# A change to a kernel

A Trainium2 kernel in raw Bass. Each change is traced through the code before it is run; then its result is given, and at the end why.

## The inputs

The reference program's inputs, by name, type and shape:

~~~text
L0_attn_x: float32 [4, 2048, 256]
L0_attn_rkv_w: float32 [1536, 256]
L0_attn_out_w: float32 [256, 512]
L0_attn_time_decay: float32 [256]
L0_attn_time_first: float32 [256]
L0_attn_time_decay_rev: float32 [256]
L0_attn_time_first_rev: float32 [256]
L0_ffn_gate_w: float32 [32, 256]
L0_ffn_gate_b: float32 [32]
L0_ffn_w1: float32 [32, 257, 1024]
L0_ffn_w2: float32 [32, 1025, 256]
L1_attn_wq: float32 [256, 256]
L1_attn_wk: float32 [256, 256]
L1_attn_wv: float32 [256, 256]
L1_ffn_router_prob: float32 [4, 512, 4]
L1_ffn_norm_w: float32 [256]
L1_ffn_norm_b: float32 [256]
L1_ffn_q_w: float32 [256, 256]
L1_ffn_q_b: float32 [256]
L1_ffn_k_w: float32 [256, 256]
L1_ffn_k_b: float32 [256]
L1_ffn_v_w: float32 [256, 256]
L1_ffn_v_b: float32 [256]
L1_ffn_o_w: float32 [256, 256]
L1_ffn_o_b: float32 [256]
~~~

## The kernel

This version passes the check below. Parts that the changes do not touch are left out, as marked.

~~~python
from contextlib import ExitStack
import concourse.bass as bass
from concourse import mybir
F32 = mybir.dt.float32
F32R = mybir.dt.float32r
ALU = mybir.AluOpType
ACT = mybir.ActivationFunctionType
AX_X = mybir.AxisListType.X
P = 128
B, T, D = 4, 2048, 256
TOK = B * T
GT = 512
J = GT // P
NG = TOK // GT
CC = D // P
EPS = 1e-5
def wait(eng, sem, value, step=None):
    if isinstance(value, int):
        if value > 0:
            eng.wait_ge(sem, value)
        return
    eng.wait_ge(sem, value)
    if step is not None:
        eng.sem_inc(step, 1)
# ... lines 25 to 37 left out
    def __init__(self, eng, sem, per_round, step=None):
        self.eng, self.sem, self.per, self.step = eng, sem, per_round, step
# ... lines 40 to 48 left out
    def link(self, ins, apart=False):
# ... lines 50 to 60 left out
    def sb(self, name, shape, dt=F32):
        return self.ctx.enter_context(self.nc.sbuf_tensor(f"{self.tag}_{name}", shape, dt))
    def ps(self, name, shape, dt=F32):
        return self.ctx.enter_context(self.nc.psum_tensor(f"{self.tag}_{name}", shape, dt))
    def sem(self, name):
        self.sems.append(self.nc.alloc_semaphore(name=f"{self.tag}_{name}"))
        return self.sems[-1]
def group(v, g):
    if isinstance(g, int):
        return v[g]
    n = len(v.shape)
    axes = " ".join("abcdef"[:n - 1])
    return v[bass.ds(g, 1)].rearrange(f"o {axes} -> (o a) {' '.join('abcdef'[1:n - 1])}")
def tokens(ap):
    return ap.rearrange("(g j p) n -> g p j n", j=J, p=P)
def held(ap):
    return ap.rearrange("(g p j) n -> g p j n", j=J, p=P)
# ... lines 78 to 80 left out
        ins = nc.vector.bn_stats(stats[:, j, :], src[:, j, :])
    ch.link(ins, apart=True)
    for j in range(J):
        ins = nc.vector.bn_aggr(mv[:, j, :], stats[:, j, :])
# ... lines 85 to 90 left out
        ins = nc.vector.tensor_scalar(dst[:, j, :], src[:, j, :], mv[:, j, 0:1], rstd[:, j:j + 1],
                                      ALU.subtract, ALU.mult)
    return ins
def phase_norm_x(nc, x_v, ident_d, xnT_d):
    NX = 4
    with ExitStack() as ctx:
        m = Mem(nc, ctx, "nx")
        X = [m.sb(f"X{u}", [P, J, D]) for u in range(NX)]
        XN, XT = ([m.sb(f"XN{u}", [P, J, D]) for u in range(2)], [m.sb(f"XT{u}", [P, CC, GT]) for u in range(3)])
# ... lines 100 to 104 left out
        ident = m.sb("ident", [P, P])
        PT = [m.ps(f"PT{u}", [P, CC, GT]) for u in range(2)]
        x_ld = [m.sem(f"x_ld{u}") for u in range(NX)]
        t_st = [m.sem(f"t_st{u}") for u in range(3)]
        const_ld, half_set, stat, var, eps, rs, xn_done, turned, xt = (m.sem(n) for n in (
# ... lines 110 to 196 left out
def phase_attention(nc, tag, H, DH, scale, qk_d, v_d, out_d, ident_d, units=None):
    N = len(units) if units else B * H
    NBLK = T // P
    W = 512
    NCH = T // W
    NQ = 3 * DH
# ... lines 203 to 269 left out
    with ExitStack() as ctx:
# ... lines 271 to 280 left out
        ident = m.sb("ident", [P, P])
        if TWO:
            O = [m.sb(f"O{u}", [P, NBLK, DH]) for u in range(2)]
            REC = [m.sb(f"REC{u}", [P, W // P, NCH]) for u in range(2)]
            FO = [m.sb(f"FO{u}", [P, W]) for u in range(2)]
        else:
# ... lines 287 to 289 left out
            O = [m.sb(f"O{u}", [P, W]) for u in range(2)]
# ... lines 291 to 307 left out
        def set_ones(eng, u):
            for h in HALVES:
                lo = (h + NQ) // 32 * 32
# ... lines 311 to 419 left out
        def _(pool):
# ... lines 421 to 440 left out
            def add(it, i, kb):
# ... lines 442 to 680 left out
def phase_wkv(nc, xnT_d, wT_d, decay_d, first_d, ident_d, ycat_d):
# ... lines 682 to 685 left out
    with ExitStack() as ctx:
# ... lines 687 to 690 left out
        XT = [m.sb(f"XT{u}", [P, CC, T]) for u in range(2)]
# ... lines 692 to 695 left out
        ident = m.sb("ident", [P, P])
# ... lines 697 to 703 left out
        stored, x_ld = ([m.sem(f"{q}{u}") for u in range(2)] for q in ("stored", "x_ld"))
# ... lines 705 to 743 left out
        def _(pe):
            pe.wait_ge(const_ld, 64)
            def project(b, n):
# ... lines 747 to 750 left out
                for q, free in enumerate((dd, v_got, r_got)):
                    row = (dr * 3 + ROW[q]) * D + h * P
                    wait(pe, free, g)
                    for tt in range(TC // 512):
                        t0 = span(dr, c) + tt * 512
# ... lines 756 to 779 left out
        def _(act):
# ... lines 781 to 784 left out
            def weights(b, n):
# ... lines 786 to 789 left out
                nc.scalar.activation(timed(V[s][:, :], dr), PQ[1][:, :], ACT.Copy).then_inc(v_got, 1)
# ... lines 791 to 798 left out
                nc.scalar.activation(E1[s][:, :], DL[s][:, :], ACT.Relu, bias=pc[:, j:j + 1]).then_inc(relu, 1)
# ... lines 800 to 821 left out
        def _(pool):
            for g in range(B * NU):
# ... lines 824 to 828 left out
                nc.gpsimd.tensor_tensor(EV[s][:, :], E2S[s][:, :], V[s][:, :], ALU.mult).then_inc(pv, 1)
                wait(pool, n_put, g - 1)
                wait(pool, ex, 4 * g + 3)
                nc.gpsimd.tensor_tensor(T2[s][:, :], E2[s][:, :], V[s][:, :], ALU.mult).then_inc(pv, 1)
        @block.vector
        def _(dve):
            dve.wait_ge(const_ld, 64)
            dve.wait_ge(w_exp, 1)
            nc.vector.tensor_scalar(w[:, :], w[:, :], -1.0, None, ALU.mult).then_inc(w_ready, 1)
# ... lines 838 to 840 left out
            nc.vector.tensor_tensor(pc[:, :], w[:, :], u_[:, :], ALU.add).then_inc(w_ready, 1)
# ... lines 842 to 867 left out
            def sums(b, n):
# ... lines 869 to 871 left out
                nc.vector.tensor_tensor_scan(NUM[s][:, 1:TC + 1], E1S[s][:, :], EV[s][:, :], NUM[s][:, 0:1],
                                             ALU.mult, ALU.add).then_inc(num_done, 1)
                wait(dve, ex, 4 * g + 4)
                nc.vector.tensor_tensor_scan(DEN[s][:, 1:TC + 1], E1S[s][:, :], E2S[s][:, :], DEN[s][:, 0:1],
                                             ALU.mult, ALU.add).then_inc(den_done, 1)
                wait(dve, n_put, g - 1)
                wait(dve, num_done, g + 1)
                nc.vector.tensor_tensor(T1[s][:, :], E1[s][:, :], NUM[s][:, 0:TC], ALU.mult).then_inc(t1_done, 1)
# ... lines 880 to 882 left out
                nc.vector.tensor_tensor(PD[s][:, :], E1[s][:, :], DEN[s][:, 0:TC], ALU.mult).then_inc(t3_done, 1)
# ... lines 884 to 887 left out
            def denominator(b, n):
                s, g = n % 2, NU * b + n
                wait(dve, t3_done, g + 1)
                nc.vector.tensor_tensor(PD[s][:, :], PD[s][:, :], E2[s][:, :], ALU.add).then_inc(d_done, 1)
                wait(dve, er_min, g + 1)
                wait(dve, d_done, g + 1)
                nc.vector.scalar_tensor_tensor(out=PD[s][:, :], in0=ER[s][:, :], scalar=1.0, in1=PD[s][:, :],
                                               op0=ALU.add, op1=ALU.mult).then_inc(p_done, 1)
            def result(b, n):
# ... lines 897 to 901 left out
                nc.vector.tensor_tensor(timed(Y[s][:, :], dr), NP[:, :], G[s][:, :], ALU.mult).then_inc(y_done, 1)
# ... lines 903 to 916 left out
            denominator(*last)
            result(*last)
EXPERTS = 32
HEADS1, DH1 = 16, 16
HEADS2, DH2 = 8, 32
# ... lines 922 to 934 stand in the diff
        ST0, ST1 = (m.sb(q, [P, J, 6]) for q in ("ST0", "ST1"))
        MV0, MV1 = (m.sb(q, [P, J, 2]) for q in ("MV0", "MV1"))
        VE0, VE1, RS0, RS1, nhalf = (m.sb(q, [P, J]) for q in ("VE0", "VE1", "RS0", "RS1", "nhalf"))
        ident = m.sb("ident", [P, P])
        GW = m.sb("GW", [P, CC, EXPERTS])
        GB = m.sb("GB", [B * EXPERTS, 1])
        PA = [m.ps(f"PA{u}", [P, J, D]) for u in range(2)]
        PT = m.ps("PT", [P, CC, GT])
        PG = m.ps("PG", [B * EXPERTS, GT])
        const_ld, ow_ld, half_set, o_stat, o_var, o_cent, a_done, stat0, stat1, var0, var1, eps0, eps1, rs0, rs1 = (
            m.sem(n) for n in ("const_ld", "ow_ld", "half_set", "o_stat", "o_var", "o_cent", "a_done", "stat0",
                               "stat1", "var0", "var1", "eps0", "eps1", "rs0", "rs1"))
        x_sum, xn_done, half_turned, turned, xt, gated, logits = (m.sem(n) for n in (
            "x_sum", "xn_done", "half_turned", "turned", "xt", "gated", "logits"))
# ... lines 949 to 970 stand in the diff
            for dst, ap in ((ident[:, :], ident_d), (GW[:, :, :], gw_d.rearrange("(c p) n -> p c n", p=P))):
                sp.dma_start(dst, ap).then_inc(const_ld, 16)
            for b in range(B):
                sp.dma_start(GB[b * EXPERTS:(b + 1) * EXPERTS, :], gb_d).then_inc(const_ld, 16)
# ... lines 975 to 981 left out
            for u in range(NX):
                sp.wait_ge(x_st[u], 16 * len(range(u, NGR, NX)))
        @block.gpsimd
        def _(pool):
            nc.gpsimd.memset(nhalf[:, :], -0.5).then_inc(half_set, 1)
            pool.wait_ge(half_set, 1)
            def scale0(g):
                wait(pool, var0, g + 1)
                nc.gpsimd.tensor_scalar(VE0[:, :], MV0[:, :, 1], EPS, None, ALU.add).then_inc(eps0, 1)
                wait(pool, eps0, g + 1)
                nc.gpsimd.tensor_tensor(RS0[:, :], VE0[:, :], nhalf[:, :], ALU.pow).then_inc(rs0, 1)
            def scale1(g):
                wait(pool, var1, g + 1)
                nc.gpsimd.tensor_scalar(VE1[:, :], MV1[:, :, 1], EPS, None, ALU.add).then_inc(eps1, 1)
                wait(pool, eps1, g + 1)
                nc.gpsimd.tensor_tensor(RS1[:, :], VE1[:, :], nhalf[:, :], ALU.pow).then_inc(rs1, 1)
# ... lines 998 to 1003 left out
        def _(pe):
            def source(g):
                u = g % 2
                wait(pe, a_ld[u], 16 * (g // 2 + 1))
                wait(pe, x_sum, g - 1)
                for j in range(J):
                    for q in range(NC):
                        ins = nc.tensor.matmul(PA[u][:, j, :], A[u][:, q, j * P:(j + 1) * P], OC[:, q, :],
                                               start=(q == 0), stop=(q == NC - 1))
                ins.then_inc(a_done, 1)
            def turn(g):
                wait(pe, xn_done, g + 1)
                for c in range(CC):
# ... lines 1017 to 1044 stand in the diff
                for c in range(CC):
                    if c < CC - 1:
# ... lines 1047 to 1065 stand in the diff
                wait(dve, a_done, g + 1)
                for j in range(J):
                    ins = nc.vector.bn_stats(ST0[:, j, :], PA[g % 2][:, j, :])
                ins.then_inc(stat0, 1)
                wait(dve, stat0, g + 1)
                for j in range(J):
                    ins = nc.vector.bn_aggr(MV0[:, j, :], ST0[:, j, :])
                ins.then_inc(var0, 1)
            def add(g):
                u = g % NX
                wait(dve, rs0, g + 1)
                wait(dve, x_ld[u], 16 * (g // NX + 1))
                for j in range(J):
                    ins = nc.vector.scalar_tensor_tensor(out=X[u][:, j, :], in0=PA[g % 2][:, j, :],
                                                         scalar=RS0[:, j:j + 1], in1=X[u][:, j, :],
                                                         op0=ALU.mult, op1=ALU.add)
                ins.then_inc(x_sum, 1)
            def stats_x(g):
                wait(dve, x_sum, g + 1)
                for j in range(J):
                    ins = nc.vector.bn_stats(ST1[:, j, :], X[g % NX][:, j, :])
                ins.then_inc(stat1, 1)
                wait(dve, stat1, g + 1)
                for j in range(J):
                    ins = nc.vector.bn_aggr(MV1[:, j, :], ST1[:, j, :])
                ins.then_inc(var1, 1)
# ... lines 1092 to 1098 stand in the diff
            for q in range(NC):
                ins = nc.vector.bn_stats(OST[:, q, :], OW[:, q, :])
            ins.then_inc(o_stat, 1)
            dve.wait_ge(o_stat, 1)
            for q in range(NC):
                ins = nc.vector.bn_aggr(OMV[:, q, :], OST[:, q, :])
            ins.then_inc(o_var, 1)
            dve.wait_ge(o_var, 1)
            for q in range(NC):
                ins = nc.vector.tensor_scalar(OC[:, q, :], OW[:, q, :], OMV[:, q, 0:1], None, ALU.subtract)
            ins.then_inc(o_cent, 1)
            stats_a(0)
            for g in range(NGR):
                add(g)
                stats_x(g)
                normed(g)
                if g + 1 < NGR:
                    stats_a(g + 1)
def phase_sliced(nc, ao_d, x_d, xnew_d, scales, ident_d, w_d, bias_d, nw_d, nb_d, qk_d, v_d):
    E4 = T // GT
    NGR = B * E4
    H, DH = HEADS2, DH2
    NX = 3
    tag = "r6"
    with ExitStack() as ctx:
        m = Mem(nc, ctx, tag)
        A = [m.sb(f"A{u}", [P, J, D]) for u in range(NX)]
        X = [m.sb(f"X{u}", [P, J, D]) for u in range(NX)]
        XS, XI = ([m.sb(f"{q}{u}", [P, J, D]) for u in range(2)] for q in ("XS", "XI"))
        XT = [m.sb(f"XT{u}", [P, CC, GT]) for u in range(2)]
        ST0, ST1 = (m.sb(q, [P, J, 6]) for q in ("ST0", "ST1"))
        MV0, MV1 = (m.sb(q, [P, J, 2]) for q in ("MV0", "MV1"))
        VE0, RS0 = (m.sb(q, [P, J]) for q in ("VE0", "RS0"))
# ... lines 1132 to 1134 left out
        ident = m.sb("ident", [P, P])
# ... lines 1136 to 1140 left out
        BCE = m.sb("BCE", [P, E4, 2 * CC])
# ... lines 1142 to 1145 left out
        PT = m.ps("PT", [P, CC, GT])
        PO = [m.ps(f"PO{a}", [P, CC, GT]) for a in range(2)]
        PV = m.ps("PV", [P, J, D])
        const_ld, half_set, stat0, stat1, var0, var1, eps0, eps1, rs0, rs1 = (m.sem(n) for n in (
            "const_ld", "half_set", "stat0", "stat1", "var0", "var1", "eps0", "eps1", "rs0", "rs1"))
        nb0_done, x_sum, xs_done, xi_done, turned, xt, proj, vproj = (m.sem(n) for n in (
# ... lines 1152 to 1154 left out
        a_ld, x_ld = ([m.sem(f"{n}{u}") for u in range(NX)] for n in ("a_ld", "x_ld"))
        xs_st, l_st = ([m.sem(f"{n}{u}") for u in range(2)] for n in ("xs_st", "l_st"))
        block = ctx.enter_context(nc.Block())
        def rows(e):
# ... lines 1159 to 1164 left out
        def _(sp):
            def load(g):
                b, e = divmod(g, E4)
                u = g % NX
                wait(sp, x_sum, g - NX + 1)
                sp.dma_start(A[u][:, :, :], ao_d[b][:, e * J:(e + 1) * J, :]).then_inc(a_ld[u], 16)
                wait(sp, xi_done, g - NX + 1)
                wait(sp, xs_done, g - NX + 1)
                sp.dma_start(X[u][:, :, :], group(held(x_d), g)).then_inc(x_ld[u], 16)
            def store(g):
                u = g % 2
                wait(sp, xs_done, g + 1)
                sp.dma_start(group(held(xnew_d), g), XS[u][:, :, :]).then_inc(xs_st[u], 16)
# ... lines 1178 to 1193 left out
            sp.dma_start(ident[:, :], ident_d).then_inc(const_ld, 16)
# ... lines 1195 to 1211 left out
        def _(pool):
            nc.gpsimd.memset(nhalf[:, :, :], -0.5).then_inc(half_set, 1)
            pool.wait_ge(half_set, 1)
            def scale0(g):
                wait(pool, var0, g + 1)
                nc.gpsimd.tensor_scalar(VE0[:, :], MV0[:, :, 1], EPS, None, ALU.add).then_inc(eps0, 1)
                wait(pool, eps0, g + 1)
                nc.gpsimd.tensor_tensor(RS0[:, :], VE0[:, :], nhalf[:, 0, :], ALU.pow).then_inc(rs0, 1)
            def scale1(g):
                wait(pool, var1, g + 1)
                nc.gpsimd.tensor_scalar(VE1[:, 0, :], MV1[:, :, 1], 1.0 + EPS, EPS * EPS, ALU.mult,
                                        ALU.add).then_inc(eps1, 1)
                nc.gpsimd.tensor_scalar(VE1[:, 1, :], MV1[:, :, 1], EPS, None, ALU.add).then_inc(eps1, 1)
                wait(pool, eps1, 2 * g + 2)
                nc.gpsimd.tensor_tensor(scales[:, g, :, :], VE1[:, :, :], nhalf[:, :, :], ALU.pow).then_inc(rs1, 1)
# ... lines 1227 to 1232 left out
        def _(pe):
# ... lines 1234 to 1246 left out
            def turn(g):
                wait(pe, xi_done, g + 1)
                wait(pe, xt, g)
# ... lines 1250 to 1253 left out
                ins.then_inc(turned, 1)
            def project(g):
                e, u = g % E4, g % 2
                ks = rows(e)
                wait(pe, xt, g + 1)
# ... lines 1259 to 1261 left out
                for a in range(2):
                    wait(pe, lo_done, so_far(g - 1, CC * a + (CC if a else len(rows((g - 1) % E4))) - 1))
                    for h in range(CC if a else len(ks)):
                        for c, k in enumerate(ks):
                            lo = a * D + h * P
# ... lines 1267 to 1279 left out
        def _(act):
            def shifted(g):
                u = g % 2
                wait(act, x_sum, g + 1)
                wait(act, nb0_done, g + 1)
                wait(act, xs_st[u], 16 * (g // 2))
                for j in range(J):
                    ins = nc.scalar.activation(XS[u][:, j, :], X[g % NX][:, j, :], ACT.Identity,
                                               bias=NB0[u][:, j:j + 1])
                ins.then_inc(xs_done, 1)
            def copy_turned(g):
                wait(act, turned, g + 1)
                wait(act, vproj, g - 1)
                nc.scalar.activation(XT[g % 2][:, :, :], PT[:, :, :], ACT.Copy).then_inc(xt, 1)
            def high(g):
                e, u = g % E4, g % 2
                wait(act, l_st[u], 80 * (g // 2))
                for a in range(2):
                    wait(act, proj, 2 * g + a + 1)
                    for c in range(CC if a else len(rows(e))):
                        q = a * CC + c
                        nc.scalar.activation(HI[u][:, q, :], PO[a][:, c, :], ACT.Identity,
                                             bias=BCE[:, e, q:q + 1]).then_inc(hi_done, 1)
# ... lines 1303 to 1308 left out
        def _(dve):
            def stats_a(g):
                wait(dve, a_ld[g % NX], 16 * (g // NX + 1))
                for j in range(J):
                    ins = nc.vector.bn_stats(ST0[:, j, :], A[g % NX][:, j, :])
                ins.then_inc(stat0, 1)
                wait(dve, stat0, g + 1)
                for j in range(J):
                    ins = nc.vector.bn_aggr(MV0[:, j, :], ST0[:, j, :])
                ins.then_inc(var0, 1)
            def add(g):
                u = g % NX
                wait(dve, rs0, g + 1)
                wait(dve, x_ld[u], 16 * (g // NX + 1))
# ... lines 1323 to 1325 left out
                ins.then_inc(x_sum, 1)
                wait(dve, xs_done, g - 1)
                nc.vector.scalar_tensor_tensor(out=NB0[g % 2][:, :], in0=MV0[:, :, 0], scalar=-1.0, in1=RS0[:, :],
                                               op0=ALU.mult, op1=ALU.mult).then_inc(nb0_done, 1)
            def stats_x(g):
                wait(dve, x_sum, g + 1)
                for j in range(J):
                    ins = nc.vector.bn_stats(ST1[:, j, :], X[g % NX][:, j, :])
                ins.then_inc(stat1, 1)
                wait(dve, stat1, g + 1)
                for j in range(J):
                    ins = nc.vector.bn_aggr(MV1[:, j, :], ST1[:, j, :])
                ins.then_inc(var1, 1)
            def inner(g):
                u = g % 2
                wait(dve, rs1, g + 1)
                wait(dve, turned, g - 1)
# ... lines 1343 to 1355 left out
            def values(g):
# ... lines 1357 to 1359 left out
                nc.vector.tensor_tensor(VB[u][:, :, :, :], PV[:, :, :].rearrange("p j (h d) -> p h j d", d=DH),
                                        bv, ALU.add).then_inc(v_done, 1)
            stats_a(0)
# ... lines 1363 to 1365 left out
            for c in range(CC):
                nc.vector.tensor_scalar(WS[:, c, :], WQ[:, c, :], NW[:, c:c + 1], None, ALU.mult).then_inc(w_scaled, 1)
            for g in range(NGR):
                add(g)
                stats_x(g)
                if g + 1 < NGR:
                    stats_a(g + 1)
                inner(g)
                if g == 0:
                    dve.wait_ge(b_put, 1)
                    nc.vector.tensor_tensor(BCE[:, :, :],
                                            PO[0][:, 0, 0:E4 * 2 * CC].rearrange("p (e q) -> p e q", q=2 * CC),
                                            BC[:, :].unsqueeze(1).to_broadcast([P, E4, 2 * CC]),
                                            ALU.add).then_inc(b_done, 1)
                    nc.vector.tensor_tensor(BVE[:, :, :], PV[:, :, :],
                                            BV[:, :].unsqueeze(1).to_broadcast([P, E4, D]), ALU.add).then_inc(b_done, 1)
# ... lines 1382 to 1386 left out
            values(NGR - 1)
def phase_rope(nc, routed_d, eo_d, x_d, xnew_d, ident_d, w_d, rope_d, qk_d, v_d):
    E4 = T // GT
    NGR = B * E4
    H, DH = HEADS1, DH1
# ... lines 1392 to 1408 stand in the diff
        ident = m.sb("ident", [P, P])
        MEAN = m.sb("MEAN", [P, P])
        WQ, WC = (m.sb(q, [P, CC, 3 * D]) for q in ("WQ", "WC"))
        ROPE = m.sb("ROPE", [P, NBK, 2, 2, DH // 2])
        COS, SIN = (m.sb(q, [P, NBK, DH // 2, 2]) for q in ("COS", "SIN"))
        TS = [m.sb(f"TS{u}", [P, 2 * D]) for u in range(2)]
        QR = [m.sb(f"QR{u}", [P, J, 2 * D]) for u in range(2)]
        QF = [m.sb(f"QF{u}", [P, GT]) for u in range(2)]
        HI = [m.sb(f"HI{u}", [P, 4, GT], F32R) for u in range(2)]
        LO = [m.sb(f"LO{u}", [P, 4, GT], F32R) for u in range(2)]
        VB = [m.sb(f"VB{u}", [P, H, J, VW]) for u in range(2)]
        PA = m.ps("PA", [P, J, D])
        PT = m.ps("PT", [P, CC, GT])
        QK = [m.ps(f"QK{u}", [P, 2 * D]) for u in range(2)]
        PV = m.ps("PV", [P, 2, D])
        PQ = m.ps("PQ", [P, GT])
# ... lines 1425 to 1432 stand in the diff
        a_ld, x_ld, x_st = ([m.sem(f"{n}{u}") for u in range(NX)] for n in ("a_ld", "x_ld", "x_st"))
        l_st = [m.sem(f"l_st{u}") for u in range(2)]
        block = ctx.enter_context(nc.Block())
        @block.sync
        def _(sp):
# ... lines 1438 to 1445 stand in the diff
                sp.dma_start(X[u][:, :, :], group(held(x_d), g)).then_inc(x_ld[u], 16)
            def store(g):
                wait(sp, x_sum, g + 1)
                sp.dma_start(group(held(xnew_d), g), X[g % NX][:, :, :]).then_inc(x_st[g % NX], 16)
            def store_qkv(g):
                b, e = divmod(g, E4)
# ... lines 1452 to 1454 left out
                sp.dma_start(out[:, :, e * J:(e + 1) * J, :], VB[u][:, :, :, :]).then_inc(l_st[u], 16)
                qk = qk_d.rearrange("a l (b h) d t -> b a l (h d) t", b=B)[b]
                for a in range(2):
                    wait(sp, split_done, 4 * g + 2 * a + 2)
                    for part, tile in enumerate((HI, LO)):
# ... lines 1460 to 1466 stand in the diff
            sp.dma_start(ROPE[:, :, :, :, :], rope_d).then_inc(const_ld, 16)
            load(1)
            for g in range(NGR):
                if g + 2 < NGR:
                    load(g + 2)
# ... lines 1472 to 1476 left out
            for u in range(NX):
                sp.wait_ge(x_st[u], 16 * len(range(u, NGR, NX)))
# ... lines 1479 to 1481 left out
        def _(pool):
# ... lines 1483 to 1486 left out
            ins.then_inc(vb_set, 1)
            pool.wait_ge(vb_set, 1)
            for u in range(2):
                ins = nc.gpsimd.memset(VB[u][:, :, :, DH:DH + 1], 1.0)
# ... lines 1491 to 1498 stand in the diff
                wait(pool, var1, g + 1)
                nc.gpsimd.tensor_scalar(VE1[:, :], MV1[:, :, 1], EPS, None, ALU.add).then_inc(eps1, 1)
                wait(pool, roped, J * (g - 1))
                wait(pool, v_done, 2 * (g - 1))
                wait(pool, eps1, g + 1)
                nc.gpsimd.tensor_tensor(RS1[g % 2][:, :], VE1[:, :], nhalf[:, :], ALU.pow).then_inc(rs1, 1)
# ... lines 1505 to 1525 left out
                    split(g - 1, 3)
            for k in range(4):
                split(NGR - 1, k)
        @block.tensor
# ... lines 1530 to 1541 stand in the diff
                    wait(pe, xt, CC * (g - 1) + c + 1)
                    for j in range(J):
                        ins = nc.tensor.transpose(PT[:, c, j * P:(j + 1) * P],
                                                  X[g % NX][:, j, c * P:(c + 1) * P], ident[:, :])
                    if c < CC - 1:
                        ins.then_inc(half_turned, 1)
                ins.then_inc(turned, 1)
            def project(g, j):
                u = g % 2
                wait(pe, xt, CC * (g + 1))
                wait(pe, roped, J * g + j - 1)
                for c in range(CC):
                    ins = nc.tensor.matmul(QK[j % 2][:, :], XT[u][:, c, j * P:(j + 1) * P], WC[:, c, 0:2 * D],
                                           start=(c == 0), stop=(c == CC - 1))
                ins.then_inc(proj, 1)
            def project_v(g, q):
                u = g % 2
                wait(pe, v_done, 2 * g + q)
                for jj in range(2):
                    j = 2 * q + jj
                    for c in range(CC):
                        ins = nc.tensor.matmul(PV[:, jj, :], XT[u][:, c, j * P:(j + 1) * P], WC[:, c, 2 * D:3 * D],
                                               start=(c == 0), stop=(c == CC - 1))
                ins.then_inc(vproj, 1)
            def turn_qk(g, k):
# ... lines 1567 to 1570 left out
                for j in range(J):
                    ins = nc.tensor.transpose(PQ[:, j * P:(j + 1) * P], QR[u][:, j, k * P:(k + 1) * P], ident[:, :])
# ... lines 1573 to 1601 left out
        def _(act):
            def copy_turned(g):
                for c in range(CC):
                    if c < CC - 1:
                        wait(act, half_turned, g + 1)
                    else:
                        wait(act, turned, g + 1)
                    wait(act, vproj, 2 * (g - 1))
                    nc.scalar.activation(XT[g % 2][:, c, :], PT[:, c, :], ACT.Copy).then_inc(xt, 1)
            def take_qk(g, k):
                wait(act, qk_put, 4 * g + k + 1)
                wait(act, split_done, 4 * g + k - 1)
                nc.scalar.activation(QF[k % 2][:, :], PQ[:, :], ACT.Copy).then_inc(qk_got, 1)
            def values(g, q):
                u = g % 2
                wait(act, vproj, 2 * g + q + 1)
                wait(act, rs1, g + 1)
                wait(act, l_st[u], 80 * (g // 2))
                for jj in range(2):
                    j = 2 * q + jj
# ... lines 1622 to 1630 stand in the diff
                values(g, 0)
                if g > 0:
                    take_qk(g - 1, 2)
                    take_qk(g - 1, 3)
                values(g, 1)
            for k in range(4):
# ... lines 1637 to 1651 stand in the diff
                wait(dve, x_ld[u], 16 * (g // NX + 1))
                for j in range(J):
                    ins = nc.vector.scalar_tensor_tensor(out=X[u][:, j, :], in0=PA[:, j, :], scalar=RS0[:, j:j + 1],
                                                         in1=X[u][:, j, :], op0=ALU.mult, op1=ALU.add)
                ins.then_inc(x_sum, 1)
            def stats_x(g):
                wait(dve, x_sum, g + 1)
                for j in range(J):
                    ins = nc.vector.bn_stats(ST1[:, j, :], X[g % NX][:, j, :])
                ins.then_inc(stat1, 1)
                wait(dve, stat1, g + 1)
                for j in range(J):
                    ins = nc.vector.bn_aggr(MV1[:, j, :], ST1[:, j, :])
                ins.then_inc(var1, 1)
            def rope(g, j):
                u, blk, n = g % 2, J * (g % E4) + j, J * g + j
# ... lines 1668 to 1671 left out
                wait(dve, rs1, g + 1)
                nc.vector.scalar_tensor_tensor(out=ts, in0=qk[:, :, :, ::-1], scalar=RS1[u][:, j:j + 1], in1=sin,
                                               op0=ALU.mult, op1=ALU.mult).then_inc(crossed, 1)
                wait(dve, crossed, n + 1)
                nc.vector.scalar_tensor_tensor(out=qk, in0=qk, scalar=RS1[u][:, j:j + 1], in1=cos,
                                               op0=ALU.mult, op1=ALU.mult).then_inc(direct, 1)
                if j == 0:
# ... lines 1679 to 1685 stand in the diff
            dve.wait_ge(o_stat, 1)
            for b in range(B):
                ins = nc.vector.bn_aggr(OMV[:, b, :], OST[:, b, :])
            ins.then_inc(o_var, 1)
            dve.wait_ge(o_var, 1)
# ... lines 1691 to 1697 stand in the diff
            for c in range(CC):
                nc.vector.tensor_tensor(WC[:, c, 0:2 * D], WQ[:, c, 0:2 * D], QK[0][:, :],
                                        ALU.subtract).then_inc(w_cent, 1)
                nc.vector.tensor_tensor(WC[:, c, 2 * D:3 * D], WQ[:, c, 2 * D:3 * D], PV[:, 0, :],
                                        ALU.subtract).then_inc(w_cent, 1)
            dve.wait_ge(const_ld, 32)
            for r in range(2):
                nc.vector.tensor_copy(COS[:, :, :, r], ROPE[:, :, 0, 1, :]).then_inc(tables, 1)
                nc.vector.tensor_scalar(SIN[:, :, :, r], ROPE[:, :, 1, 1, :], 2.0 * r - 1.0, None,
# ... lines 1707 to 1714 stand in the diff
                    add(g + 1)
                    stats_x(g + 1)
                rope(g, 2)
                rope(g, 3)
def phase_experts(nc, rows, LG, w1_d, w2_d, pick_d, ident_d, w_d, o_d):
    HID = 1024
    NB, HC = T // P, HID // P
    NE = EXPERTS
    EG = NE // 4
    BE = B * NE
    E4 = T // GT
    with ExitStack() as ctx:
# ... lines 1727 to 1737 left out
        held_rows = rows[:, :, :, :].rearrange("p g j d -> p (g j d)")
# ... lines 1739 to 1749 left out
        ident = m.sb("ident", [P, P])
# ... lines 1751 to 1802 left out
        def _(dve):
# ... lines 1804 to 1807 left out
            nc.vector.tensor_scalar(LG[:, :], LG[:, :], rtotal[:, 0:1], None, ALU.mult).then_inc(soft, 1)
# ... lines 1809 to 1849 left out
        def _(act):
            act.wait_ge(nmax_done, 1)
            nc.scalar.activation(LG[:, :], LG[:, :], ACT.Exp, bias=nmax[:, 0:1],
                                 accum_out=total[:, 0:1]).then_inc(exp_done, 1)
# ... lines 1854 to 1914 left out
def phase_final(nc, ao_d, ow_d, ob_d, scales, x_d, out_d):
    E4 = T // GT
    NGR = B * E4
    NX, NZ = 4, 3
    tag = "fin"
    with ExitStack() as ctx:
        m = Mem(nc, ctx, tag)
        AT = [m.sb(f"AT{u}", [P, CC, GT]) for u in range(3)]
        X = [m.sb(f"X{u}", [P, J, D]) for u in range(NX)]
# ... lines 1924 to 1932 left out
        PA = [m.ps(f"PA{u}", [P, J, D]) for u in range(2)]
        ow_ld, ob_ld, half_set, a_done, biased, z_done, rest_done, stat, var, eps, rs, y_done, nb_done, xo_done = (
            m.sem(n) for n in ("ow_ld", "ob_ld", "half_set", "a_done", "biased", "z_done", "rest_done", "stat", "var",
                               "eps", "rs", "y_done", "nb_done", "xo_done"))
        x_ld = [m.sem(f"x_ld{u}") for u in range(NX)]
        a_ld = [m.sem(f"a_ld{u}") for u in range(3)]
# ... lines 1939 to 2017 left out
        def _(dve):
            def add(g):
# ... lines 2020 to 2061 left out
def sandwich(nc, d, out_d):
# ... lines 2063 to 2075 left out
    ident = d["ident"]
    with nc.sbuf_tensor("scales", [P, NG, 2, J], F32) as scales:
        phase_norm_x(nc, tokens(d["x"]), ident, xnT)
        phase_wkv(nc, xnT, d["rkv_w"], d["decay"], d["first"], ident, ycat)
        with nc.sbuf_tensor("rows", [P, NG, J, D], F32) as rows, nc.sbuf_tensor("lg", [B * EXPERTS, T], F32) as lg:
# ... lines 2081 to 2133 left out
~~~

## The check

Each version is built for the chip and then run in the instruction-level simulator with its race detector on. The run must end, and the outputs must be finite and agree with the reference within bounds. A version can fail by a data race, a semaphore race, a deadlock, NaN or inf, wrong values, a read of memory that it has not written, or a refusal by the build. The simulator fills memory that was never written with NaN and refuses most reads of bytes that still belong to an earlier tile.

## Change 1, to the kernel above

~~~diff
--- before.py
+++ after.py
@@ -922,13 +922,14 @@
 def phase_gate(nc, y_d, ow_d, x_d, xnew_d, rows, lg, ident_d, gw_d, gb_d):
     E4 = T // GT
     NGR = B * E4
-    NX, NC = 3, 2 * CC
+    NX, NC, NT = 3, 2 * CC, 2 * B
+    ORDER = [b * E4 + e for e in range(E4) for b in range(B)]
     tag = "r2"
     with ExitStack() as ctx:
         m = Mem(nc, ctx, tag)
         A = [m.sb(f"A{u}", [P, NC, GT]) for u in range(2)]
         X = [m.sb(f"X{u}", [P, J, D]) for u in range(NX)]
-        XT = [m.sb(f"XT{u}", [P, CC, GT]) for u in range(2)]
+        XT = [m.sb(f"XT{u}", [P, CC, GT]) for u in range(NT)]
         OW, OC = (m.sb(q, [P, NC, D]) for q in ("OW", "OC"))
         OST = m.sb("OST", [P, NC, 6])
         OMV = m.sb("OMV", [P, NC, 2])
@@ -949,22 +950,20 @@
         x_ld, x_st = ([m.sem(f"{n}{u}") for u in range(NX)] for n in ("x_ld", "x_st"))
         a_ld = [m.sem(f"a_ld{u}") for u in range(2)]
         block = ctx.enter_context(nc.Block())
-        def experts_of(g):
-            return slice(g // E4 * EXPERTS, (g // E4 + 1) * EXPERTS)
         @block.sync
         def _(sp):
             def load_a(g):
                 wait(sp, a_done, g - 1)
-                sp.dma_start(A[g % 2][:, :, :], group(y_d.rearrange("q p (g t) -> g p q t", t=GT), g))\
+                sp.dma_start(A[g % 2][:, :, :], group(y_d.rearrange("q p (g t) -> g p q t", t=GT), ORDER[g]))\
                     .then_inc(a_ld[g % 2], 16)
             def load_x(g):
                 u = g % NX
                 wait(sp, xn_done, g - NX + 1)
                 wait(sp, x_st[u], 16 * (g // NX))
-                sp.dma_start(X[u][:, :, :], group(tokens(x_d), g)).then_inc(x_ld[u], 16)
+                sp.dma_start(X[u][:, :, :], group(tokens(x_d), ORDER[g])).then_inc(x_ld[u], 16)
             def store(g):
                 wait(sp, x_sum, g + 1)
-                sp.dma_start(group(held(xnew_d), g), X[g % NX][:, :, :]).then_inc(x_st[g % NX], 16)
+                sp.dma_start(group(held(xnew_d), ORDER[g]), X[g % NX][:, :, :]).then_inc(x_st[g % NX], 16)
             sp.dma_start(OW[:, :, :], ow_d.rearrange("(q p) n -> p q n", p=P)).then_inc(ow_ld, 16)
             load_a(0)
             load_x(0)
@@ -1017,28 +1016,29 @@
                     wait(pe, xt, CC * (g - 1) + c + 1)
                     for j in range(J):
                         ins = nc.tensor.transpose(PT[:, c, j * P:(j + 1) * P],
-                                                  rows[:, g, j, c * P:(c + 1) * P], ident[:, :])
+                                                  rows[:, ORDER[g], j, c * P:(c + 1) * P], ident[:, :])
                     if c < CC - 1:
                         ins.then_inc(half_turned, 1)
                 ins.then_inc(turned, 1)
-            def gate(g):
-                wait(pe, xt, CC * (g + 1))
-                wait(pe, logits, g)
+            def gate(e):
+                wait(pe, xt, CC * B * (e + 1))
+                wait(pe, logits, e)
                 for c in range(CC):
-                    ins = nc.tensor.matmul(PG[experts_of(g), :], GW[:, c, :], XT[g % 2][:, c, :],
-                                           start=(c == 0), stop=(c == CC - 1))
+                    for b in range(B):
+                        ins = nc.tensor.matmul(PG[b * EXPERTS:(b + 1) * EXPERTS, :], GW[:, c, :],
+                                               XT[(B * e + b) % NT][:, c, :], start=(c == 0), stop=(c == CC - 1))
                 ins.then_inc(gated, 1)
             pe.wait_ge(o_cent, 1)
             source(0)
             source(1)
             pe.wait_ge(const_ld, 16 * (2 + B))
             for g in range(NGR):
-                if g > 0:
-                    gate(g - 1)
+                if g > 0 and g % B == 0:
+                    gate(g // B - 1)
                 turn(g)
                 if g + 2 < NGR:
                     source(g + 2)
-            gate(NGR - 1)
+            gate(E4 - 1)
         @block.scalar
         def _(act):
             def copy_turned(g):
@@ -1047,19 +1047,18 @@
                         wait(act, half_turned, g + 1)
                     else:
                         wait(act, turned, g + 1)
-                    wait(act, gated, g - 1)
-                    nc.scalar.activation(XT[g % 2][:, c, :], PT[:, c, :], ACT.Copy).then_inc(xt, 1)
-            def take_logits(g):
-                es = experts_of(g)
-                wait(act, gated, g + 1)
-                nc.scalar.activation(lg[es, g % E4 * GT:(g % E4 + 1) * GT], PG[es, :], ACT.Identity,
-                                     bias=GB[es, 0:1]).then_inc(logits, 1)
+                    wait(act, gated, g // B - NT // B + 1)
+                    nc.scalar.activation(XT[g % NT][:, c, :], PT[:, c, :], ACT.Copy).then_inc(xt, 1)
+            def take_logits(e):
+                wait(act, gated, e + 1)
+                nc.scalar.activation(lg[:, e * GT:(e + 1) * GT], PG[:, :], ACT.Identity,
+                                     bias=GB[:, 0:1]).then_inc(logits, 1)
             act.wait_ge(const_ld, 16 * (2 + B))
             for g in range(NGR):
-                if g > 0:
-                    take_logits(g - 1)
+                if g > 0 and g % B == 0:
+                    take_logits(g // B - 1)
                 copy_turned(g)
-            take_logits(NGR - 1)
+            take_logits(E4 - 1)
         @block.vector
         def _(dve):
             def stats_a(g):
@@ -1092,7 +1091,7 @@
             def normed(g):
                 wait(dve, rs1, g + 1)
                 for j in range(J):
-                    ins = nc.vector.tensor_scalar(rows[:, g, j, :], X[g % NX][:, j, :], MV1[:, j, 0:1],
+                    ins = nc.vector.tensor_scalar(rows[:, ORDER[g], j, :], X[g % NX][:, j, :], MV1[:, j, 0:1],
                                                   RS1[:, j:j + 1], ALU.subtract, ALU.mult)
                 ins.then_inc(xn_done, 1)
             dve.wait_ge(ow_ld, 16)
@@ -1392,17 +1391,20 @@
     VW = 32
     NX = 3
     NBK = T // P
+    LANES = (0, 64)
     tag = "r4"
     with ExitStack() as ctx:
         m = Mem(nc, ctx, tag)
-        A = [m.sb(f"A{u}", [EXPERTS, GT]) for u in range(NX)]
+        A = [m.sb(f"A{u}", [P, GT // 2]) for u in range(NX)]
         X = [m.sb(f"X{u}", [P, J, D]) for u in range(NX)]
         XT = [m.sb(f"XT{u}", [P, CC, GT]) for u in range(2)]
-        O, OC = (m.sb(q, [EXPERTS, B, D]) for q in ("O", "OC"))
-        OST = m.sb("OST", [EXPERTS, B, 6])
-        OMV = m.sb("OMV", [EXPERTS, B, 2])
-        ST0, ST1 = (m.sb(q, [P, J, 6]) for q in ("ST0", "ST1"))
-        MV0, MV1 = (m.sb(q, [P, J, 2]) for q in ("MV0", "MV1"))
+        O, OC = (m.sb(q, [P, B, D]) for q in ("O", "OC"))
+        OST = m.sb("OST", [P, B, 6])
+        OMV = m.sb("OMV", [P, B, 2])
+        SQ = m.sb("SQ", [P, D])
+        SS = m.sb("SS", [P, J])
+        ST1 = m.sb("ST1", [P, J, 6])
+        MV1 = m.sb("MV1", [P, J, 2])
         VE0, VE1, RS0 = (m.sb(q, [P, J]) for q in ("VE0", "VE1", "RS0"))
         RS1 = [m.sb(f"RS1{u}", [P, J]) for u in range(2)]
         nhalf = m.sb("nhalf", [P, J])
@@ -1425,8 +1427,8 @@
         const_ld, w_ld, o_ld, half_set, mean_set, vb_set, o_stat, o_var, o_cent, w_mean, w_cent, tables = (
             m.sem(n) for n in ("const_ld", "w_ld", "o_ld", "half_set", "mean_set", "vb_set", "o_stat", "o_var",
                                "o_cent", "w_mean", "w_cent", "tables"))
-        a_done, stat0, stat1, var0, var1, eps0, eps1, rs0, rs1, x_sum, turned, xt, half_turned = (m.sem(n) for n in (
-            "a_done", "stat0", "stat1", "var0", "var1", "eps0", "eps1", "rs0", "rs1", "x_sum", "turned", "xt",
+        a_done, stat1, var0, var1, eps0, eps1, rs0, rs1, x_sum, turned, xt, half_turned = (m.sem(n) for n in (
+            "a_done", "stat1", "var0", "var1", "eps0", "eps1", "rs0", "rs1", "x_sum", "turned", "xt",
             "half_turned"))
         proj, vproj, crossed, direct, roped, v_done, qk_put, qk_got, hi_done, split_done = (m.sem(n) for n in (
             "proj", "vproj", "crossed", "direct", "roped", "v_done", "qk_put", "qk_got", "hi_done", "split_done"))
@@ -1438,8 +1440,10 @@
             def load(g):
                 b, e = divmod(g, E4)
                 u = g % NX
-                wait(sp, a_done, g - NX + 1)
-                sp.dma_start(A[u][:, :], routed_d[b][:, e * GT:(e + 1) * GT]).then_inc(a_ld[u], 16)
+                wait(sp, a_done, J * (g - NX + 1))
+                for k, lo in enumerate(LANES):
+                    t0 = e * GT + k * GT // 2
+                    sp.dma_start(A[u][lo:lo + EXPERTS, :], routed_d[b][:, t0:t0 + GT // 2]).then_inc(a_ld[u], 16)
                 wait(sp, turned, g - NX + 1)
                 wait(sp, stat1, g - NX + 1)
                 wait(sp, x_st[u], 16 * (g // NX))
@@ -1460,7 +1464,8 @@
                         out = qk[a, part].rearrange("(c p) t -> p c t", p=P)
                         sp.dma_start(out[:, :, e * GT:(e + 1) * GT],
                                      tile[u][:, 2 * a:2 * a + 2, :].bitcast(F32)).then_inc(l_st[u], 16)
-            sp.dma_start(O[:, :, :], eo_d.rearrange("b e d -> e b d")).then_inc(o_ld, 16)
+            for lo in LANES:
+                sp.dma_start(O[lo:lo + EXPERTS, :, :], eo_d.rearrange("b e d -> e b d")).then_inc(o_ld, 16)
             load(0)
             sp.dma_start(WQ[:, :, :], w_d.rearrange("(c p) n -> p c n", p=P)).then_inc(w_ld, 16)
             sp.dma_start(ident[:, :], ident_d).then_inc(const_ld, 16)
@@ -1491,8 +1496,8 @@
             ins.then_inc(vb_set, 1)
             pool.wait_ge(half_set, 1)
             def scale0(g):
-                wait(pool, var0, g + 1)
-                nc.gpsimd.tensor_scalar(VE0[:, :], MV0[:, :, 1], EPS, None, ALU.add).then_inc(eps0, 1)
+                wait(pool, var0, J * (g + 1))
+                nc.gpsimd.tensor_scalar(VE0[:, :], SS[:, :], 1.0 / D, EPS, ALU.mult, ALU.add).then_inc(eps0, 1)
                 wait(pool, eps0, g + 1)
                 nc.gpsimd.tensor_tensor(RS0[:, :], VE0[:, :], nhalf[:, :], ALU.pow).then_inc(rs0, 1)
             def scale1(g):
@@ -1530,12 +1535,13 @@
         def _(pe):
             def source(g):
                 u = g % NX
-                wait(pe, a_ld[u], 16 * (g // NX + 1))
+                wait(pe, a_ld[u], 32 * (g // NX + 1))
                 wait(pe, x_sum, g)
-                for j in range(J):
-                    ins = nc.tensor.matmul(PA[:, j, :], A[u][:, j * P:(j + 1) * P], OC[:, g // E4, :],
-                                           start=True, stop=True)
-                ins.then_inc(a_done, 1)
+                for jj in range(J // 2):
+                    for k, lo in enumerate(LANES):
+                        ins = nc.tensor.matmul(PA[:, k * J // 2 + jj, :], A[u][lo:lo + EXPERTS, jj * P:(jj + 1) * P],
+                                               OC[lo:lo + EXPERTS, g // E4, :], start=True, stop=True)
+                        ins.then_inc(a_done, 1)
             def turn(g):
                 wait(pe, x_sum, g + 1)
                 for c in range(CC):
@@ -1622,9 +1628,19 @@
                     ins = nc.scalar.activation(VB[u][:, :, j, 0:DH], PV[:, jj, :].rearrange("p (h d) -> p h d", d=DH),
                                                ACT.Identity, scale=RS1[u][:, j:j + 1])
                 ins.then_inc(v_done, 1)
+            def squares(g):
+                wait(act, a_done, J * (g + 1))
+                wait(act, eps0, g)
+                for j in range(J):
+                    if j > 0 or g > 0:
+                        wait(act, var0, J * g + j)
+                    nc.scalar.activation(SQ[:, :], PA[:, j, :], ACT.Square, accum_out=SS[:, j:j + 1]).then_inc(var0, 1)
+            squares(0)
             act.wait_ge(vb_set, 2)
             for g in range(NGR):
                 copy_turned(g)
+                if g + 1 < NGR:
+                    squares(g + 1)
                 if g > 0:
                     take_qk(g - 1, 0)
                     take_qk(g - 1, 1)
@@ -1637,15 +1653,6 @@
                 take_qk(NGR - 1, k)
         @block.vector
         def _(dve):
-            def stats_a(g):
-                wait(dve, a_done, g + 1)
-                for j in range(J):
-                    ins = nc.vector.bn_stats(ST0[:, j, :], PA[:, j, :])
-                ins.then_inc(stat0, 1)
-                wait(dve, stat0, g + 1)
-                for j in range(J):
-                    ins = nc.vector.bn_aggr(MV0[:, j, :], ST0[:, j, :])
-                ins.then_inc(var0, 1)
             def add(g):
                 u = g % NX
                 wait(dve, rs0, g + 1)
@@ -1679,7 +1686,7 @@
                     wait(dve, qk_put, 4 * (g - 1))
                 wait(dve, direct, n + 1)
                 nc.vector.tensor_tensor(QR[u][:, j, :], QK[j % 2][:, :], TS[j % 2][:, :], ALU.add).then_inc(roped, 1)
-            dve.wait_ge(o_ld, 16)
+            dve.wait_ge(o_ld, 32)
             for b in range(B):
                 ins = nc.vector.bn_stats(OST[:, b, :], O[:, b, :])
             ins.then_inc(o_stat, 1)
@@ -1691,7 +1698,6 @@
             for b in range(B):
                 ins = nc.vector.tensor_scalar(OC[:, b, :], O[:, b, :], OMV[:, b, 0:1], None, ALU.subtract)
             ins.then_inc(o_cent, 1)
-            stats_a(0)
             add(0)
             stats_x(0)
             dve.wait_ge(w_mean, 1)
@@ -1707,8 +1713,6 @@
                                         ALU.mult).then_inc(tables, 1)
             dve.wait_ge(tables, 4)
             for g in range(NGR):
-                if g + 1 < NGR:
-                    stats_a(g + 1)
                 rope(g, 0)
                 rope(g, 1)
                 if g + 1 < NGR:
~~~

### Trace

1. The hunks, in order.
- `phase_gate` header: `NT` = 8, `ORDER`, eight `XT` slots.
- DMAs, `turn`, `normed`: DRAM groups and `rows` are indexed by `ORDER[g]`.
- `gate(e)`: eight matmuls into four 32-partition slices of `PG`; touches `xt`, `logits`, `gated`.
- `copy_turned`, `take_logits(e)`: new `gated` waits, one activation over all of `PG`.
- `phase_rope` buffers: `A` becomes [128, 256]; `O`, `OC`, `OST`, `OMV` get 128 partitions; `SQ`, `SS` are new; `ST0`, `MV0`, `stat0` go.
- `load` and the `O` load: two DMAs each, at partitions 0 and 64; touch `a_done`, `a_ld`, `o_ld`.
- `scale0` reads `SS` and waits for `var0` 4(g+1).
- `source`: four matmuls from two row positions into `PA`.
- `squares` is added on ScalarE, `stats_a` removed from VectorE, and the `o_ld` wait becomes 32.

2. `ORDER` is [0, 4, 8, 12, 1, 5, ..., 15], a permutation. `load_a`, `load_x`, `store`, `normed` and `turn` all apply it, so step g handles batch g % 4, chunk g // 4 throughout. In `gate(e)`, slot `(B * e + b) % NT` is step 4e+b: batch b, chunk e. `take_logits` writes columns `e * GT` onward for all batches, the layout the old `experts_of` gave.

3. Gate semaphores. `copy_turned(g)` increments `xt` twice, so `gate(e)` waiting for `CC * B * (e + 1)` = 8, 16, 24, 32 covers steps up to 4e+3. Slot reuse: `wait(act, gated, g // B - NT // B + 1)` gives no wait for g < 8, 1 for g = 8..11 (slots 0..3, read by `gate(0)`), 2 for g = 12..15 (slots 4..7, read by `gate(1)`). `wait(pe, logits, e)` protects `PG`. Cycle? PE runs `turn(0..3)` before `gate(0)`; ScalarE runs `copy_turned(0..3)` before `take_logits(0)`. `turn(4)` needs `xt` 7 and 8, already given. Both queues advance.

4. Do four open accumulation groups in the one bank of `PG` clear each other's bits? The order is c = 0 with `start` for b = 0..3, then c = 1. The Trainium skill, PSUM — Partial Sum Buffer, states that a start clears only the quadrants that matmul writes and that groups in different quadrants of a bank are independent. Each output is `b * EXPERTS:(b + 1) * EXPERTS`, exactly one quadrant at 0, 32, 64, 96. These are column tiles, which that page permits in one bank on disjoint partitions; it also says matmuls complete in program order, so one `gated` increment suffices. The sums survive.

5. Space in `phase_gate`: six more `XT` slots of 4096 bytes add 24 KiB. `A` 16 + `X` 12 + `XT` 32 + `OW`/`OC` 8 + `rows` 64 + `lg` 8 is 140 KiB plus small tiles, well below the limit.

6. Rope `load`. `a_done` now rises by 4 per group; `J * (g - NX + 1)` is 4 at g = 3, meaning `source(0)` has finished with `A[0]`. For g < 3 the value is not positive and `wait` skips it. Two DMAs add 32 to `a_ld[u]`, and `32 * (g // NX + 1)` is the full count; the next pair on that slot waits for `a_done`, so no later increment can fill it. `k * GT // 2` evaluates to 0 and 256. `source` reads `A[u][lo:lo + EXPERTS, ...]` only, both ranges written. Output index `k * J // 2 + jj` runs 0, 2, 1, 3, holding tokens 256k + 128jj, the old block j.

7. Row tiles in `PA`: with 1 KiB per j, slices 0 and 1 form the first bank, 2 and 3 the second, given a bank-aligned start. Lane 0 writes j = 0, 1 and lane 64 writes j = 2, 3, so different row tiles never share a bank. Both operands of each matmul start at `lo`.

8. Who writes `O` before its first read? The declaration is now `m.sb(q, [P, B, D])`. The only printed writers are `sp.dma_start(O[lo:lo + EXPERTS, :, :], ...)` for lo = 0 and 64: partitions 0..31 and 64..95. After `dve.wait_ge(o_ld, 32)` the unchanged line `nc.vector.bn_stats(OST[:, b, :], O[:, b, :])` runs. Its `:` meant 32 partitions before and means 128 now. At b = 0 it reads partitions 32..63 and 96..127 of `O`, which no DMA wrote. The diff adds no memset, and `O` was filled by the DMA alone before. This is the first VectorE instruction of the printed prologue, and no schedule avoids it. `tensor_scalar(OC[:, b, :], O[:, b, :], ...)` repeats the read, so `OST`, `OMV` and `OC` take NaN or leftover values in those partitions. The matmuls read `OC[lo:lo + EXPERTS, ...]` only, so the outputs stay clean, but the read itself falls on bytes this tensor never wrote, likely bytes of an earlier phase's freed tiles. The check counts that as a failure.

9. `squares(g)`. `wait(act, a_done, J * (g + 1))` covers all four matmuls. `wait(act, eps0, g)` keeps `SS` until `scale0(g-1)` has read it. `wait(act, var0, J * g + j)` chains the writes of `SQ`: values 1, 2, 3 for g = 0, then 4..7, and 60..63 for g = 15. `scale0` waits for 4(g+1), after all four columns of `SS`. Each column is written once per group; whether `accum_out` starts from zero the Trainium skill does not say.

10. `PA` across engines: `add(g)` waits for `rs0` g+1, behind `eps0` and `var0`, so VectorE reads follow the ScalarE reads. `source(g+1)` waits for `x_sum` g+1, after both. `RS0` is rewritten by `scale0(g+1)` only after `squares(g+1)`, `source(g+1)` and thus `add(g)`. The removed `stats_a` took the VectorE waits on `a_done` and `stat0` with it; this chain replaces the first, and `ST0` is gone.

11. Values: rows of `OC` have zero mean over D, so rows of `PA` do too, and `SS / D + EPS` equals variance plus `EPS`.

12. Can `squares(g + 1)` block ScalarE? It stands ahead of `take_qk(g - 1, 0)` and `values(g, 0)` and needs `source(g+1)`, which itself needs only `x_sum` g+1 and the load. A cycle needs a PE instruction ahead of it that waits on `qk_got` or `v_done` of those later calls. The PE main loop is left out, so this stays open.

13. Weighing. The gate rewrite closes at every wait, and the bank and accumulation questions close in steps 4 and 7. The read in step 8 is certain on every schedule and comes in the rope prologue, ahead of any loop deadlock from step 12, which is only possible. The remaining doubt is whether the simulator stops at a read whose results are never consumed. The forecast is a failure by a read of unwritten or stale partitions of `O`.

Verdict before the run: it reads memory that it has not written, or goes out of bounds (chance of passing: 17 in 100).

### Result

The version read memory that it had not written, or went out of bounds.

~~~text
RuntimeError: Attempt to read data for sbuf tensor r4_O (id: 126) accessed memory that's potentially conflicting with
  - rows (line 2084, 
~~~

## Trying a fix

Step 8 found this fault: `r4_O` in the message is its `O`, and `rows` names the earlier bytes that it called likely; the text is cut after line 2084. A repair must keep all three prologue loops on the loaded lanes; slicing needs no filler write or extra semaphore.

~~~diff
--- before.py
+++ after.py
@@ -1689,13 +1689,17 @@
             dve.wait_ge(o_ld, 32)
             for b in range(B):
-                ins = nc.vector.bn_stats(OST[:, b, :], O[:, b, :])
+                for lo in LANES:
+                    ins = nc.vector.bn_stats(OST[lo:lo + EXPERTS, b, :], O[lo:lo + EXPERTS, b, :])
             ins.then_inc(o_stat, 1)
             dve.wait_ge(o_stat, 1)
             for b in range(B):
-                ins = nc.vector.bn_aggr(OMV[:, b, :], OST[:, b, :])
+                for lo in LANES:
+                    ins = nc.vector.bn_aggr(OMV[lo:lo + EXPERTS, b, :], OST[lo:lo + EXPERTS, b, :])
             ins.then_inc(o_var, 1)
             dve.wait_ge(o_var, 1)
             for b in range(B):
-                ins = nc.vector.tensor_scalar(OC[:, b, :], O[:, b, :], OMV[:, b, 0:1], None, ALU.subtract)
+                for lo in LANES:
+                    ins = nc.vector.tensor_scalar(OC[lo:lo + EXPERTS, b, :], O[lo:lo + EXPERTS, b, :],
+                                                  OMV[lo:lo + EXPERTS, b, 0:1], None, ALU.subtract)
             ins.then_inc(o_cent, 1)
             add(0)
~~~

Every read of `O`, `OST` and `OMV` now stays on partitions 0..31 and 64..95, which the two DMAs fill, and `source` reads `OC` only there. Each instruction's operands start in one quadrant, and the last instruction of each loop still carries the single increment, so no count moves. The remaining risk is step 12: the left-out tensor loop may place `source(g + 1)` behind something that needs a later `take_qk`, a deadlock that the first fault would have hidden. Chance of passing: 82 in 100.

The patched version passed the check.

The pass confirms that confining the three prologue loops to the loaded lanes ends the refused read, and that no deadlock of step 12 follows in the simulator; it was not run on a chip. It cures the fault and adds no wait. It gives up the single instruction per batch: each loop issues eight instead of four. Filling the idle partitions of `O` before the read would be another place, so the "must" above is too strict. The two DMAs fill those partitions of `O` only; in `OST` and `OMV` the sliced `bn_stats` and `bn_aggr` write them. No hunk was tested alone.

## Why change 1 failed

The deciding rule is the check's: most reads of bytes that still belong to an earlier tile are refused, `bn_stats` on `O` here among them, whether or not the result is used. Before the change `O` had 32 partitions and one DMA filled them all. Only the checker objects: the Trainium skill, VectorE: DVE Perf Modes, says the partition lanes are independent, and the printed matmuls read `OC[lo:lo + EXPERTS, g // E4, :]`.

The trace in hindsight. The forecast of a failure was right, and step 8 decided it by the right cause. One sentence is too narrow: step 12's "A cycle needs a PE instruction ahead of it". `squares(g + 1)` also waits for `eps0` g+1 from `scale0(g)` on GpSimd and, through `source(g+1)`, for a load in the sync queue, which also holds `store_qkv` with its wait on `split_done`; a cycle could close through those queues too.

Step 13's doubt is settled: the simulator stops at the read although the results go unused. The patched version keeps `squares`, the `PA` row tiles and the gate rewrite. So in the simulator step 12's deadlock does not occur, and step 9's `accum_out` doubt gives no wrong values; neither is shown for a chip. Step 12 rested on the left-out PE, GpSimd and sync loop lines, step 7 on an assumed bank-aligned `PA`, and step 8's "filled by the DMA alone" on left-out lines.

To carry over. When a change widens a tile's partition count but loads only some partition ranges, re-read every unchanged `[:, ...]` access to that tile, since it now spans the new count. Under this check, most reads need, in each partition read, an earlier write under that tile's name, even if the result there is never used.
